# Choice of DMA queue for the projection blocks' DRAM round trip: the first key block is issued from the scalar engine instead of the sync engine

A Trainium2 kernel in raw Bass, reviewed for correctness before it was run.

## The reference

~~~python
import numpy as np
import jax
import jax.numpy as jnp
def _softmax(x, axis=-1):
    return jax.nn.softmax(x, axis=axis)
def _gelu(x):
    return jax.nn.gelu(x, approximate=True)
def _silu(x):
    return jax.nn.silu(x)
def _sigmoid(x):
    return jax.nn.sigmoid(x)
def _layernorm(x, axis=-1, eps=1e-05):
    m = jnp.mean(x, axis=axis, keepdims=True)
    v = jnp.var(x, axis=axis, keepdims=True)
    return (x - m) / jnp.sqrt(v + eps)
def _scatter_add(tgt, idx, src, axis=0):
    return tgt.at[idx].add(src)
def _segment_sum(src, seg, n):
    return jax.ops.segment_sum(src, seg, n)
kernel_name = 'mk_xattn_ffn_d1_seqx_r4_bd3beb'
def setup_inputs(seed: int=0):
    np.random.seed(seed)
    _w = jnp.asarray
    def _rec_inputs():
        import jax
        import jax.numpy as jnp
        _rk = jax.random.key(seed)
        x = 7.22e-05 + 1 * jax.random.normal(jax.random.fold_in(_rk, 1), (2, 512, 256), jnp.float32)
        _lenS = 512 - jax.random.randint(jax.random.fold_in(_rk, 7), (2,), 0, max(1, 512 // 4) + 1, jnp.int32)
        _lenS2 = 1024 - jax.random.randint(jax.random.fold_in(_rk, 8), (2,), 0, max(1, 1024 // 4) + 1, jnp.int32)
        _ctx_1024P = jax.random.normal(jax.random.fold_in(_rk, 11), (2, 16, 256), jnp.float32)
        _ctx_1024c = jax.random.dirichlet(jax.random.fold_in(_rk, 511), 0.3 * jnp.ones((16,), jnp.float32), (2, 1024))
        _ctx_1024t = jnp.einsum('bsk,bkd->bsd', _ctx_1024c, _ctx_1024P)
        _ctx_1024t = _ctx_1024t * jax.lax.rsqrt(jnp.mean(jnp.square(_ctx_1024t)) + 1e-12) * 0.953939
        ctx_1024 = 4.13588e-05 + 0.999923 * (_ctx_1024t + 0.3 * jax.random.normal(jax.random.fold_in(_rk, 611), (2, 1024, 256), jnp.float32))
        return (x, ctx_1024)
    x, ctx_1024 = _rec_inputs()
    def _L0_xattn_setup():
        import jax, jax.numpy as jnp
        import numpy as np
        B, S, E, H = (4, 512, 256, 16)
        D = E // H
        key = jax.random.key(seed)
        ks = jax.random.split(key, 12)
        s_in = 1.0 / np.sqrt(E)
        inp = {'query': jax.random.normal(ks[0], (B, S, E), jnp.float32), 'key': jax.random.normal(ks[1], (B, S, E), jnp.float32), 'value': jax.random.normal(ks[2], (B, S, E), jnp.float32), 'Wq': jax.random.normal(ks[3], (H, E, D), jnp.float32) * s_in, 'bq': jax.random.normal(ks[4], (H, D), jnp.float32) * s_in, 'Wk': jax.random.normal(ks[5], (H, E, D), jnp.float32) * s_in, 'bk': jax.random.normal(ks[6], (H, D), jnp.float32) * s_in, 'Wv': jax.random.normal(ks[7], (H, E, D), jnp.float32) * s_in, 'bv': jax.random.normal(ks[8], (H, D), jnp.float32) * s_in, 'Wo': jax.random.normal(ks[9], (E, E), jnp.float32) * s_in, 'bo': jax.random.normal(ks[10], (E,), jnp.float32) * s_in}
        return inp
    _L0_xattn_all = _L0_xattn_setup()
    _L0_xattn_in = {k: v for k, v in _L0_xattn_all.items() if k in ('Wq', 'bq', 'Wk', 'bk', 'Wv', 'bv', 'Wo', 'bo')}
    del _L0_xattn_all
    def _L0_ffn_setup():
        import math
        import jax, jax.numpy as jnp
        import numpy as np
        TOP_K = 2
        _GELU_C = math.sqrt(2.0 / math.pi)
        def gelu_new(x):
            return 0.5 * x * (1.0 + jnp.tanh(_GELU_C * (x + 0.044715 * x * x * x)))
        key = jax.random.key(seed)
        ks = jax.random.split(key, 6)
        B, T, C, E, H = (2, 512, 256, 8, 1024)
        s_in = 1.0 / math.sqrt(C)
        s_hid = 1.0 / math.sqrt(H)
        return {'x': jax.random.normal(ks[0], (B, T, C), dtype=jnp.float32), 'router_w': jax.random.normal(ks[1], (E, C), dtype=jnp.float32) * s_in, 'w_fc': jax.random.normal(ks[2], (E, C, H), dtype=jnp.float32) * s_in, 'b_fc': jax.random.normal(ks[3], (E, H), dtype=jnp.float32) * 0.02, 'w_proj': jax.random.normal(ks[4], (E, H, C), dtype=jnp.float32) * s_hid, 'b_proj': jax.random.normal(ks[5], (E, C), dtype=jnp.float32) * 0.02}
    _L0_ffn_all = _L0_ffn_setup()
    _L0_ffn_in = {k: v for k, v in _L0_ffn_all.items() if k in ('router_w', 'w_fc', 'b_fc', 'w_proj', 'b_proj')}
    del _L0_ffn_all
    return {'x': x, 'ctx_1024': ctx_1024, 'L0_xattn_Wq': _L0_xattn_in['Wq'], 'L0_xattn_bq': _L0_xattn_in['bq'], 'L0_xattn_Wk': _L0_xattn_in['Wk'], 'L0_xattn_bk': _L0_xattn_in['bk'], 'L0_xattn_Wv': _L0_xattn_in['Wv'], 'L0_xattn_bv': _L0_xattn_in['bv'], 'L0_xattn_Wo': _L0_xattn_in['Wo'], 'L0_xattn_bo': _L0_xattn_in['bo'], 'L0_ffn_router_w': _L0_ffn_in['router_w'], 'L0_ffn_w_fc': _L0_ffn_in['w_fc'], 'L0_ffn_b_fc': _L0_ffn_in['b_fc'], 'L0_ffn_w_proj': _L0_ffn_in['w_proj'], 'L0_ffn_b_proj': _L0_ffn_in['b_proj']}
def reference(x, ctx_1024, L0_xattn_Wq, L0_xattn_bq, L0_xattn_Wk, L0_xattn_bk, L0_xattn_Wv, L0_xattn_bv, L0_xattn_Wo, L0_xattn_bo, L0_ffn_router_w, L0_ffn_w_fc, L0_ffn_b_fc, L0_ffn_w_proj, L0_ffn_b_proj):
    import jax
    import jax.numpy as jnp
    def _L0_xattn_ref(query, key, value, Wq, bq, Wk, bk, Wv, bv, Wo, bo):
        import jax, jax.numpy as jnp
        import numpy as np
        B, S, E, H = (4, 512, 256, 16)
        D = E // H
        q = jnp.einsum('bse,hed->bhsd', query, Wq) + bq[None, :, None, :]
        k = jnp.einsum('bse,hed->bhsd', key, Wk) + bk[None, :, None, :]
        v = jnp.einsum('bse,hed->bhsd', value, Wv) + bv[None, :, None, :]
        scale = 1.0 / jnp.sqrt(jnp.asarray(D, q.dtype))
        scores = jnp.einsum('bhsd,bhtd->bhst', q, k) * scale
        weights = jax.nn.softmax(scores, axis=-1)
        attn = jnp.einsum('bhst,bhtd->bhsd', weights, v)
        x = attn.transpose(0, 2, 1, 3).reshape(query.shape[0], query.shape[1], -1)
        return x @ Wo + bo
    def _L0_ffn_ref(x, router_w, w_fc, b_fc, w_proj, b_proj):
        import math
        import jax, jax.numpy as jnp
        import numpy as np
        TOP_K = 2
        _GELU_C = math.sqrt(2.0 / math.pi)
        def gelu_new(x):
            return 0.5 * x * (1.0 + jnp.tanh(_GELU_C * (x + 0.044715 * x * x * x)))
        B, T, C = x.shape
        E = router_w.shape[0]
        N = B * T
        xf = x.reshape(N, C)
        logits = xf @ router_w.T
        probs = jax.nn.softmax(logits, axis=-1)
        topk_probs, topk_idx = jax.lax.top_k(probs, TOP_K)
        topk_probs = topk_probs / jnp.sum(topk_probs, axis=-1, keepdims=True)
        combine = jnp.zeros((N, E), dtype=x.dtype).at[jnp.arange(N)[:, None], topk_idx].add(topk_probs)
        h = gelu_new(jnp.einsum('nc,ech->neh', xf, w_fc) + b_fc)
        out = jnp.einsum('neh,ehc->nec', h, w_proj) + b_proj
        y = jnp.einsum('nec,ne->nc', out, combine)
        return y.reshape(B, T, C)
    x = x + _L0_xattn_ref(_layernorm(x, axis=-1), ctx_1024, ctx_1024, L0_xattn_Wq, L0_xattn_bq, L0_xattn_Wk, L0_xattn_bk, L0_xattn_Wv, L0_xattn_bv, L0_xattn_Wo, L0_xattn_bo)
    x = x + _L0_ffn_ref(_layernorm(x, axis=-1), L0_ffn_router_w, L0_ffn_w_fc, L0_ffn_b_fc, L0_ffn_w_proj, L0_ffn_b_proj)
    return x
_drawn_inputs = setup_inputs
def setup_inputs(seed=0):
    import zlib
    import numpy as np
    out = dict(_drawn_inputs(seed))
    spreads = {}
    factors = {'L0_xattn_bk': 8.0, 'L0_ffn_b_fc': 6.806, 'L0_ffn_b_proj': 4.464}
    for name, (base, spread) in spreads.items():
        noise = np.random.default_rng([zlib.crc32(name.encode()), seed]).standard_normal(out[name].shape)
        drawn = base * np.exp(spread * noise) if base else spread * noise
        out[name] = jnp.asarray(drawn.astype(out[name].dtype))
    for name, factor in factors.items():
        out[name] = (out[name] * factor).astype(out[name].dtype)
    return out
~~~

## The kernel before

This version passed the check below.

Parts that the change does not touch are left out, as marked.

~~~python
from contextlib import ExitStack
import numpy as np
import concourse.bass as bass
from concourse import mybir
F32 = mybir.dt.float32
BF16 = mybir.dt.bfloat16
U32 = mybir.dt.uint32
I32 = mybir.dt.int32
ALU = mybir.AluOpType
ACT = mybir.ActivationFunctionType
AX_X = mybir.AxisListType.X
P = 128
BANK = 512
EPS = 1e-5
PART_PAIRS = [(0, 0), (0, 1), (0, 2), (1, 0), (1, 1), (2, 0)]
class Lane:
    def __init__(self, sem):
        self.sem = sem
        self.count = 0
        self.program = []
        self.passed = {}
    def do(self, fn):
        self.program.append(fn)
    def done(self, fn):
        self.count += 1
        self.program.append(lambda e: fn(e).then_inc(self.sem, 1))
        return (self.sem, self.count)
    def dma(self, fn, sem):
        sem.count += 16
        self.program.append(lambda e: fn(e).then_inc(sem.sem, 16))
        return (sem.sem, sem.count)
    def wait(self, *tokens):
        for sem, value in tokens:
# ... lines 34 to 36 left out
    def step(self, fn):
        token = self.done(fn)
        self.wait(token)
        return token
    def emit(self, engine):
        for fn in self.program:
# ... lines 43 to 47 left out
def xattn_moe_block(nc, x, ctx_t, wq, bq, wk, bk, wv, bv, wo, bo, router_t, w1, w_proj, b_proj, out):
    N, E = x.shape
    T = ctx_t.shape[1]
    B = 2
    S, TB = N // B, T // B
    H, D = 16, 16
    NE, HID, _ = w_proj.shape
    EC = E // P
    NT = N // P
    TT = T // P
    ST = S // P
    KT = TB // P
    HG = 4
    NG = H // HG
    HPM = P // D
    NPART = 3
    STACK = D * len(PART_PAIRS)
    HC = HID // P
    SCALE = 1.0 / np.sqrt(D)
    TOKEN = E + NE
    ROW = TOKEN + 8
    TOP = 2
    SLOTS = TOP * N // P + NE - 1
    ctx = ExitStack()
    with ctx:
        def sb(name, shape, dt=F32):
            return ctx.enter_context(nc.sbuf_tensor(name, shape, dt))
        def sem(name):
            return ctx.enter_context(nc.semaphore(name))
        x_sb = sb("x_sb", [P, NT, E])
        xn = sb("xn", [P, NT, ROW])
        xT = sb("xT", [P, EC, N])
        ctx_p = sb("ctx_p", [P, EC * T])
        ctxT = ctx_p[:, :].rearrange("p (c t) -> p c t", c=EC)
        prob = ctx_p[:, :].rearrange("p (r h s) -> p r h s", r=2, h=HG)
        wq_sb, wk_sb, wv_sb, wo_sb = (sb(n, [P, EC, E]) for n in ("wq_sb", "wk_sb", "wv_sb", "wo_sb"))
        bq_sb, bk_sb = sb("bq_sb", [P, EC]), sb("bk_sb", [P, EC])
        bv_sb, bo_sb = sb("bv_sb", [P, E]), sb("bo_sb", [P, E])
        k_stack = sb("k_stack", [P, B, H, TB], BF16)
        q_stack = sb("q_stack", [P, H, N], BF16)
        v_ones = sb("v_ones", [P, TT, H, 2 * D])
        parts = sb("parts", [P, 2, NPART, 1024], BF16)
# ... lines 90 to 94 left out
        stats = sb("stats", [P, NT, 6])
        mv = sb("mv", [P, NT, 2])
        rstd = sb("rstd", [P, NT])
        mx_half = sb("mx_half", [P, 2, HG * ST, 2])
        neg_f = sb("neg_f", [P, 2, HG * ST])
        neg_p = sb("neg_p", [P, ST, NPART, HG], BF16)
        negT = sb("negT", [NPART * HG, 2, S], BF16)
        oT = rest[:, 1, 0:S]
        rsum = sb("rsum", [P, ST * HG])
        keys = k_stack[:, :, :, :].rearrange("p b h t -> p (b h t)").bitcast(F32)
        w_pr_sb = keys[:, 0:NE * HC * E]
        W1 = EC * HID + HC
        vflat = v_ones[:, :, :, :].rearrange("p t h d -> p (t h d)")
        W1_BUFS = vflat.shape[1] // W1
        w1_sb = [vflat[:, r * W1:(r + 1) * W1] for r in range(W1_BUFS)]
        qflat = q_stack[:, :, :].rearrange("p h t -> p (h t)").bitcast(F32)
        X_BUFS = 3
        sizes = [ROW] * X_BUFS + [E] * 2 + [HC * P] * 2 + [E] * 2
        starts = [sum(sizes[:n]) for n in range(len(sizes))]
        assert starts[-1] + sizes[-1] <= qflat.shape[1]
        pieces = [qflat[:, a:a + n] for a, n in zip(starts, sizes)]
        row_sb, pieces = pieces[:X_BUFS], pieces[X_BUFS:]
        rowT = [v.rearrange("p (c t) -> p c t", c=EC) for v in pieces[0:2]]
        hidT = [v.rearrange("p (c t) -> p c t", c=HC) for v in pieces[2:4]]
        y_sb = pieces[4:6]
        b_pr_sb = sb("b_pr_sb", [NE, E])
        spare = parts[:, :, :, :].rearrange("p r a t -> p (r a t)").bitcast(F32)
        used = 0
        def late(shape, dt=F32):
            nonlocal used
            n = int(np.prod(shape[1:]))
            view = spare[:, used:used + n]
            used += n
            view = view if dt == F32 else view.bitcast(dt)
            axes = "abcd"[:len(shape) - 1]
            return view.rearrange(f"p ({' '.join(axes)}) -> p {' '.join(axes)}", **dict(zip(axes, shape[1:])))
        router_sb = sb("router_sb", [P, EC, NE])
        logit = late([P, NT, NE])
        gate = late([P, NT, NE])
        red = late([P, NT])
        top8 = late([P, NT, 8])
        idx8 = late([P, NT, 8], U32)
        idxf = late([P, NT, 2])
        iota_e = late([P, NE])
        hot = late([P, 2, NT, NE])
        chosen = late([P, NT, NE // 2]).rearrange("p i e -> p (i e)").bitcast(BF16).rearrange(
            "p (i e) -> p i e", i=NT)
        before = late([P, B + 1, NE])
        place = late([P, NT, NE])
        picked = late([P, NT, NE])
        slot_f = late([P, TOP, NT])
        slot = late([P, TOP, NT], U32)
        count = late([P, NE])
        first = late([P, NE])
        sel = late([P, SLOTS, NE])
        row_f = late([P, SLOTS])
        row0 = late([P, SLOTS], I32)
        multiples = late([P, NE, NT])
        over = late([P, NE, NT])
        tiles = late([P, NE])
        ends = late([P, NE])
        upto = late([P, NE, NE])
        upto_t = late([P, NE, NE])
        number = late([P, SLOTS, NE])
        passed = late([P, SLOTS, NE + 1])
        mine = late([P, SLOTS, NE])
        expert_f = late([P, SLOTS])
        expert = late([P, SLOTS], I32)
        earlier = sb("earlier", [P, P], BF16)
        ones = sb("ones", [P, P], BF16)
        blank = late([P, ROW])
        token_i = late([P, NT + 1], I32)
        wt = sb("wt", [P, X_BUFS, NE])
        weight = sb("weight", [P, X_BUFS])
        token_u = sb("token_u", [P, X_BUFS], U32)
        combT = rest[0:NE, 0, :]
        ps = ctx.enter_context(nc.psum_tensor("ps", [P, 8, BANK], F32))
        ST_BANKS, MAX_BANKS, O_BANK, MISC = (0, 1, 2), (3, 4, 5), 6, 7
        pe, dve, act, pool, sp = (Lane(sem("s_" + n)) for n in ("pe", "dve", "act", "pool", "sp"))
        def dsem(name):
            return DmaCount(sem(name))
        d_x, d_wk, d_wq, d_wv, d_misc = (dsem(n) for n in ("d_x", "d_wk", "d_wq", "d_wv", "d_misc"))
        d_blank, d_pr, d_sent, d_y0, d_add = (dsem(n) for n in ("d_blank", "d_pr", "d_sent", "d_y0", "d_add"))
        d_w1 = [dsem(f"d_w1_{r}") for r in range(W1_BUFS)]
        d_row = [dsem(f"d_row{r}") for r in range(X_BUFS)]
        d_ctx = [dsem(f"d_ctx{b}") for b in range(B)]
        cv = ctx_t.rearrange("(c p) t -> p c t", p=P)
        def w2(w):
            return w.rearrange("(c p) n -> p c n", p=P)
        got_x = sp.dma(lambda e: e.dma_start(x_sb[:, :, :], x.rearrange("(i p) e -> p i e", p=P)), d_x)
        got_wq = [act.dma(lambda e: e.dma_start(wq_sb[:, :, :], w2(wq)), d_wq),
                  act.dma(lambda e: e.dma_start(bq_sb[:, :], bq), d_wq)][-1]
        got_wk = [sp.dma(lambda e: e.dma_start(wk_sb[:, :, :], w2(wk)), d_wk),
                  sp.dma(lambda e: e.dma_start(bk_sb[:, :], bk), d_wk)][-1]
        got_ctx = [sp.dma(lambda e: e.dma_start(ctxT[:, :, 0:TB], cv[:, :, 0:TB]), d_ctx[0])]
        got_ctx.append(sp.dma(lambda e: e.dma_start(ctxT[:, :, TB:T], cv[:, :, TB:T]), d_ctx[1]))
        got_wv = sp.dma(lambda e: e.dma_start(wv_sb[:, :, :], w2(wv)), d_wv)
        for dst, src in ((wo_sb[:, :, :], w2(wo)),
                         (bv_sb[:, :], bv.partition_broadcast(P)), (bo_sb[:, :], bo.partition_broadcast(P)),
                         (router_sb[:, :, :], w2(router_t)), (b_pr_sb[:, :], b_proj)):
            got_misc = sp.dma(lambda e, d=dst, s=src: e.dma_start(d, s), d_misc)
        pool.step(lambda e: e.memset(eps_sb[:, :], EPS))
        for m in (ident, ident_b):
            pool.step(lambda e, m=m: e.memset(m[:, :], 0.0))
            made_ident = pool.step(lambda e, m=m: e.affine_select(
                out=m[:, :], in_=m[:, :], compare_op=ALU.not_equal, fill=1.0, base=0,
                pattern=[[-1, P]], channel_multiplier=1))
        pair_of_ones = float(np.array([0x3F803F80], np.uint32).view(np.float32)[0])
        made_key_ones = pool.step(lambda e: e.memset(
            k_stack[STACK:STACK + NPART, :, :, :].rearrange("p b h t -> p (b h t)").bitcast(F32), pair_of_ones))
        made_v_ones = pool.step(lambda e: e.memset(v_ones[:, :, :, D:2 * D], 1.0))
        free = {bank: [] for bank in range(8)}
        def batch_tiles(b):
            return range(b * ST, (b + 1) * ST)
        def preload(func):
            act.wait(made_ident)
            act.step(lambda e: e.activation(unused[:, :], eps_sb[:, :], func))
        def row_statistics(i, src, ready):
            dve.wait(*ready)
            dve.step(lambda e: e.bn_stats(stats[:, i, :], src[:, i, :]))
            stats_made[i] = dve.done(lambda e: e.bn_aggr(mv[:, i, :], stats[:, i, :]))
        def deviations(b):
            act.wait(*[stats_made[i] for i in batch_tiles(b)], made_ident)
            rs = rstd[:, b * ST:(b + 1) * ST]
            std = act.done(lambda e: e.activation(rs, mv[:, b * ST:(b + 1) * ST, 1], ACT.Sqrt, bias=eps_sb[:, :]))
            dve.wait(std)
            dve.step(lambda e: e.reciprocal(rs, rs))
        stats_made = {}
        def layernorm(b, src, ready):
            for i in batch_tiles(b):
                row_statistics(i, src, ready[i])
            deviations(b)
            return {i: dve.done(lambda e, i=i: e.tensor_scalar(
                xn[:, i, 0:E], src[:, i, :], mv[:, i, 0:1], rstd[:, i:i + 1], ALU.subtract, ALU.mult))
                for i in batch_tiles(b)}
        def transpose_half(b, c, ready, bank, eng):
            pe.wait(*free[bank], made_ident)
            for j, i in enumerate(batch_tiles(b)):
                pe.wait(ready[i])
                last = pe.done(lambda e, j=j, i=i: e.transpose(
                    ps[:, bank, j * P:(j + 1) * P], xn[:, i, c * P:(c + 1) * P], ident[:, :]))
            eng.wait(last)
            dst = xT[:, c, b * S:(b + 1) * S]
            if eng is act:
                t = act.done(lambda e: e.activation(dst, ps[:, bank, :], ACT.Copy))
            else:
                t = dve.done(lambda e: e.tensor_copy(dst, ps[:, bank, :]))
            free[bank] = [t]
            return t
        d_parts = [dsem("d_parts0"), dsem("d_parts1")]
        d_stack = [dsem(f"d_stack{n}") for n in range(EC * (B + 1))]
        part_rows = [nc.dram_tensor(f"part_rows{n}", [NPART, P, 1024], BF16, kind="Internal").ap()
                     for n in range(EC * (B + 1))]
        parts_read = [None, None]
        blocks = 0
        def project(w, bias, src, cols, m, ready, banks, stack, third):
            nonlocal blocks
            slot = blocks
            r = slot % 2
            blocks += 1
            for n in range(2):
                pe.wait(*ready[n], *free[banks[n]])
                for c in range(EC):
                    last = pe.done(lambda e, n=n, c=c: e.matmul(
                        ps[:, banks[n], :], w[:, c, m * P:(m + 1) * P],
                        src[:, c, cols + n * BANK:cols + (n + 1) * BANK], start=c == 0, stop=c == EC - 1))
                yield 3
            block = ps[:, banks[0]:banks[0] + 2, :].rearrange("p a b -> p (a b)")
            act.wait(last)
            if parts_read[r]:
                act.wait(parts_read[r])
            p1 = act.done(lambda e: e.activation(parts[:, r, 0, :], block, ACT.Identity, bias=bias[:, m:m + 1]))
            yield 2
            dve.wait(p1)
            left = dve.done(lambda e: e.scalar_tensor_tensor(
                rest[:, r, :], block, bias[:, m:m + 1], parts[:, r, 0, :], ALU.add, ALU.subtract))
            free[banks[0]] = free[banks[1]] = [left]
            act.wait(left)
            p2 = act.done(lambda e: e.activation(parts[:, r, 1, :], rest[:, r, :], ACT.Copy))
            third.wait(p2)
            if third is pool:
                third.wait(left)
            p3 = third.step(lambda e: e.tensor_tensor(
                parts[:, r, 2, :], rest[:, r, :], parts[:, r, 1, :], ALU.subtract))
            sp.wait(p1, p2, p3)
            kept = sp.dma(lambda e: e.dma_start(
                part_rows[slot].rearrange("a (d h) t -> (d h) a t", d=D), parts[:, r, :, :]), d_parts[r])
            parts_read[r] = kept
            sp.wait(kept)
            stack(part_rows[slot].rearrange("a (d h) t -> (a d) h t", d=D), m, d_stack[slot])
        k_ready, q_ready = {}, {}
        def fill(dst, src, first, m, done):
            return sp.dma(lambda e: e.dma_start(
                dst[first:first + src.shape[0], m * HPM:(m + 1) * HPM, :], src), done)
        def k_block(b, m, banks, third):
            def stack(src, m, done):
                for at, n in ((0, 3), (3, 2), (5, 1)):
                    k_ready[b, m] = fill(k_stack[:, b, :, :], src[0:D * n], D * at, m, done)
            return project(wk_sb, bk_sb, ctxT, b * TB, m, [[got_wk, got_ctx[b]]] * 2, banks, stack, third)
        def q_block(m, banks, third):
            def stack(src, m, done):
                for g, (part, _) in enumerate(PART_PAIRS):
                    q_ready[m] = fill(q_stack, src[D * part:D * (part + 1)], D * g, m, done)
            return project(wq_sb, bq_sb, xT, 0, m, [[got_wq] + made for made in xT_made], banks, stack, third)
        def v_tile(t, bank):
            pe.wait(got_wv, *free[bank])
            for c in range(EC):
                last = pe.done(lambda e, c=c: e.matmul(
                    ps[:, bank, 0:E], ctxT[:, c, t * P:(t + 1) * P], wv_sb[:, c, :], start=c == 0, stop=c == EC - 1))
            act.wait(last)
            v_made[t] = act.done(lambda e: e.activation(
                v_ones[:, t, :, 0:D], ps[:, bank, 0:E].rearrange("p (h d) -> p h d", h=H), ACT.Copy))
            free[bank] = [v_made[t]]
        v_made = {}
        preload(ACT.Sqrt)
        normed = {}
        for b in range(B):
            normed.update(layernorm(b, x_sb, [[got_x]] * NT))
        xT_made = [[transpose_half(b, c, normed, 3 + 2 * b + c, act if c else dve) for c in range(EC)]
                   for b in range(B)]
        act.wait(got_wq)
        for _ in q_block(0, (0, 1), dve):
            pass
        act.wait(got_wk)
        for _ in k_block(0, 0, (2, 3), dve):
            pass
        def filler():
            for _ in k_block(0, 1, (0, 1), pool):
                pass
            for t in range(TT // 2):
                v_tile(t, 2 + t % 4)
            yield from q_block(1, (6, 7), pool)
            yield from k_block(1, 0, (0, 1), pool)
            yield from k_block(1, 1, (6, 7), pool)
            for t in range(TT // 2, TT):
                v_tile(t, t % 3)
                yield 3
        groups = B * NG
        units = [(g, hh, i, n) for g in range(groups) for hh in range(HG) for i in range(ST) for n in range(TB // BANK)]
        per_group = len(units) // groups
        LEAD = per_group + 3 * per_group // 8
        emitted = 0
        neg_made, negT_ready = {}, {}
        d_neg = [dsem(f"d_neg{n}") for n in range(3)]
        def heads(g):
            return [HG * (g % NG) + hh for hh in range(HG)]
        def max_unit():
            nonlocal emitted
            g, hh, i, n = units[emitted]
            b, h = g // NG, heads(g)[hh]
            bank = MAX_BANKS[emitted % len(MAX_BANKS)]
            pe.wait(k_ready[b, h // HPM], q_ready[h // HPM], *free[bank])
            q0 = b * S + i * P
            made = pe.done(lambda e: e.matmul(ps[:, bank, :], q_stack[0:STACK, h, q0:q0 + P],
                                              k_stack[0:STACK, b, h, n * BANK:(n + 1) * BANK], start=True, stop=True))
            dve.wait(made)
            t = dve.done(lambda e: e.tensor_reduce(mx_half[:, g % 2, hh * ST + i, n:n + 1], ps[:, bank, :],
                                                   AX_X, ALU.max))
            free[bank] = [t]
            emitted += 1
            if emitted % per_group == 0:
                negate(g, t)
        def negate(g, last_max):
            r = g % 2
            nf = neg_f[:, r, :]
            dve.wait(last_max)
            dve.step(lambda e: e.tensor_reduce(nf, mx_half[:, r, :, :], AX_X, ALU.max, negate=True))
            if g >= 1:
                dve.wait(neg_transposed[g - 1])
            for part in range(NPART):
                view = neg_p[:, :, part, :].rearrange("p i h -> p h i")
                src = nf.rearrange("p (h i) -> p h i", h=HG)
                t = dve.step(lambda e, v=view, s=src: e.tensor_copy(v, s))
                if part < NPART - 1:
                    dve.step(lambda e, v=view, s=src: e.tensor_tensor(s, s, v, ALU.subtract))
            neg_made[g] = t
        neg_transposed = {}
        def spread_max(g):
            r = g % 2
            bankT = ps[0:NPART * HG, MISC, 0:S // 2].bitcast(BF16)
            pe.wait(neg_made[g], made_ident, *free[MISC])
            for i in range(ST):
                t = pe.done(lambda e, i=i: e.transpose(
                    bankT[:, i * P:(i + 1) * P], neg_p[:, i, :, :].rearrange("p a h -> p (a h)"), ident_b[:, :]))
            neg_transposed[g] = t
            act.wait(t)
            if g >= 2:
                act.wait(negT_ready[g - 2])
            moved = act.done(lambda e: e.activation(negT[:, r, :], bankT, ACT.Copy))
            free[MISC] = [moved]
            eng = sp if g else act
            eng.wait(moved)
            b = g // NG
            for hh, h in enumerate(heads(g)):
                negT_ready[g] = eng.dma(lambda e, hh=hh, h=h: e.dma_start(
                    q_stack[STACK:STACK + NPART, h, b * S:(b + 1) * S], negT[hh:NPART * HG:HG, r, :]), d_neg[1 + r if g else 0])
        exp_done = {}
        pv_done = {}
        turn = 0
        def score_heads(step, first_head, n):
            nonlocal turn
            g, j = step // KT, step % KT
            b = g // NG
            banks = ST_BANKS if emitted < len(units) else ST_BANKS + MAX_BANKS[:1]
            at = turn * n % len(banks)
            turn += 1
            pe.wait(made_key_ones, negT_ready[g], *[t for bank in banks[at:at + n] for t in free[bank]])
            for a in range(n):
                h = heads(g)[first_head + a]
                made = pe.done(lambda e, a=a, h=h: e.matmul(
                    ps[:, banks[at + a], :], k_stack[0:STACK + NPART, b, h, j * P:(j + 1) * P],
                    q_stack[0:STACK + NPART, h, b * S:(b + 1) * S], start=True, stop=True))
            act.wait(made)
            if step >= 2:
                act.wait(pv_done[step - 2])
            t = act.done(lambda e: e.activation(
                prob[:, step % 2, first_head:first_head + n, :], ps[:, banks[at]:banks[at] + n, :],
                ACT.Exp, scale=float(SCALE)))
            for bank in banks[at:at + n]:
                free[bank] = [t]
            exp_done[step] = t
        def weighted_values(step):
            g, j = step // KT, step % KT
            b = g // NG
            pe.wait(v_made[b * KT + j], made_v_ones, exp_done[step])
            if j == 0:
                pe.wait(*free[O_BANK])
            for hh, h in enumerate(heads(g)):
                t = pe.done(lambda e, hh=hh, h=h: e.matmul(
                    ps[2 * D * hh:2 * D * (hh + 1), O_BANK, :], v_ones[:, b * KT + j, h, :],
                    prob[:, step % 2, hh, :], start=j == 0, stop=j == KT - 1))
            pv_done[step] = t
            if j == KT - 1:
                act.wait(t)
                act.wait(oT_read[g - 1] if g else made_consts)
                o_moved[g] = act.done(lambda e: e.activation(oT, ps[:, O_BANK, :], ACT.Copy))
                free[O_BANK] = [o_moved[g]]
        oT_read, o_moved, attn_made = {}, {}, {}
        def normalise(g):
            b = g // NG
            pe.wait(o_moved[g], *free[MISC])
            for i in range(ST):
                t = pe.done(lambda e, i=i: e.transpose(
                    ps[:, MISC, i * P:(i + 1) * P], oT[:, i * P:(i + 1) * P], ident[:, :]))
            oT_read[g] = t
            rows = ps[:, MISC, :].rearrange("p (i h d) -> p i h d", i=ST, h=HG)
            h0 = HG * (g % NG) * D
            dst = xn[:, b * ST:(b + 1) * ST, h0:h0 + HG * D].rearrange("p i (h d) -> p i h d", h=HG)
            rs = rsum[:, :].rearrange("p (i h) -> p i h", i=ST)
            dve.wait(t)
            dve.step(lambda e: e.reciprocal(rs, rows[:, :, :, D]))
            a = dve.done(lambda e: e.tensor_tensor(
                dst, rows[:, :, :, 0:D], rs.unsqueeze(3).to_broadcast([P, ST, HG, D]), ALU.mult))
            free[MISC] = [a]
            pool.wait(got_misc, a)
            cols = xn[:, b * ST:(b + 1) * ST, h0:h0 + HG * D]
            attn_made[g] = pool.step(lambda e: e.tensor_tensor(
                cols, cols, bv_sb[:, h0:h0 + HG * D].unsqueeze(1).to_broadcast([P, ST, HG * D]), ALU.add))
        x1_made, h2_made, y_made = {}, {}, {}
        sent = None
        y_rows = out.rearrange("(i p) e -> i p e", p=P)
        def experts_of(b, t):
            return t[:, b * ST:(b + 1) * ST]
        def spread(t, n=NE):
            return t.unsqueeze(2).to_broadcast([P, ST, n])
        def after_attention(b, banks):
            nonlocal sent
            tiles_b = slice(b * ST, (b + 1) * ST)
            turned = [None, None]
            for c in range(EC):
                ready = attn_made[b * NG + (c + 1) * NG // EC - 1]
                turned[c] = transpose_half(b, c, {i: ready for i in batch_tiles(b)}, banks[c % len(banks)], act)
                yield
                for n in range(ST // 2):
                    bank = banks[n % len(banks)]
                    pe.wait(*free[bank], turned[c])
                    for a in range(2):
                        i = b * ST + 2 * n + a
                        last = pe.done(lambda e, i=i, a=a, bank=bank, c=c: e.matmul(
                            ps[:, bank, a * E:(a + 1) * E], xT[:, c, i * P:(i + 1) * P], wo_sb[:, c, :],
                            start=True, stop=True))
                    i = b * ST + 2 * n
# ... lines 477 to 498 left out
            for c in range(EC):
                turned[c] = transpose_half(b, c, h2_made, banks[c % len(banks)], act)
                yield
            bank = banks[0]
            pe.wait(*turned, *free[bank], got_misc)
            for i in range(ST):
                for c in range(EC):
                    last = pe.done(lambda e, i=i, c=c, bank=bank: e.matmul(
                        ps[:, bank, i * NE:(i + 1) * NE], xT[:, c, (b * ST + i) * P:(b * ST + i + 1) * P],
                        router_sb[:, c, :], start=c == 0, stop=c == EC - 1))
            lg = ps[:, bank, 0:ST * NE].rearrange("p (i e) -> p i e", i=ST)
# ... lines 510 to 538 left out
            chose = dve.done(lambda e: e.tensor_tensor(
                chosen[:, tiles_b, :], hot[:, 0, tiles_b, :], hot[:, 1, tiles_b, :], ALU.add))
            bank = banks[-1]
            pe.wait(chose, made_consts, *free[bank])
            rank = ps[:, bank, 0:ST * NE].rearrange("p (i e) -> p i e", i=ST)
# ... lines 544 to 576 left out
            for i in batch_tiles(b):
                for a in range(TOP):
                    sent = pool.dma(lambda e, i=i, a=a: e.indirect_dma_start(
                        out=rows_dram, out_offset=bass.IndirectOffsetOnAxis(ap=slot[:, a, i:i + 1], axis=0),
                        in_=xn[:, i, :], in_offset=None), d_sent)
            yield
            bank = banks[0]
            pe.wait(comb_made, *free[bank])
            for n, i in enumerate(batch_tiles(b)):
# ... lines 586 to 592 left out
            for n in range(ST // 2):
                bank = banks[(1 + n) % len(banks)]
                pe.wait(combT_made, *free[bank])
                for a in range(2):
# ... lines 597 to 622 left out
        def find_rows():
            nonlocal tiles_known
            dve.done(lambda e: e.tensor_tensor(mine[:, :, :], passed[:, :, 0:NE], passed[:, :, 1:NE + 1], ALU.subtract))
            dve.step(lambda e: e.tensor_tensor(first[:, :], ends[:, :], tiles[:, :], ALU.subtract))
            dve.step(lambda e: e.tensor_tensor(sel[:, :, :], mine[:, :, :],
                                               first[:, :].unsqueeze(1).to_broadcast(wide), ALU.mult))
            dve.step(lambda e: e.tensor_reduce(row_f[:, :], sel[:, :, :], AX_X, ALU.add))
            dve.step(lambda e: e.tensor_tensor(row_f[:, :], number[:, :, 0], row_f[:, :], ALU.subtract))
# ... lines 631 to 640 left out
        assert emitted == LEAD
        pool.wait(*k_ready.values(), *q_ready.values())
        for k in range(NE):
            pool.step(lambda e, k=k: e.memset(iota_e[:, k:k + 1], float(k)))
# ... lines 645 to 649 left out
        for m in (upto, earlier, ones):
            pool.step(lambda e, m=m: e.memset(m[:, :], 1.0))
        pool.step(lambda e: e.affine_select(out=upto[:, :, :], in_=upto[:, :, :], compare_op=ALU.is_ge, fill=0.0,
                                            base=0, pattern=[[1, NE], [-1, NE]], channel_multiplier=0))
        pool.step(lambda e: e.affine_select(out=earlier[:, :], in_=earlier[:, :], compare_op=ALU.is_ge, fill=0.0,
                                            base=-1, pattern=[[1, P]], channel_multiplier=-1))
        pool.step(lambda e: e.memset(passed[:, :, 0:1], 1.0))
# ... lines 657 to 659 left out
        rows_dram = nc.dram_tensor("rows_dram", [NE * N, ROW], F32, kind="Internal").ap()
        pool.dma(lambda e: e.dma_start(y_rows[NT], blank[:, 0:E]), d_blank)
        blank_rows = rows_dram.rearrange("(n j p) r -> n p j r", p=P, j=NT // 4)
        pool.wait(got_misc, *normed.values())
        for i in range(NT):
            x_bo = pool.step(lambda e, i=i: e.tensor_tensor(x_sb[:, i, :], x_sb[:, i, :], bo_sb[:, :], ALU.add))
        def lay_blanks(n):
            nonlocal blanked
            blanked = pool.dma(lambda e: e.dma_start(
                blank_rows[n], blank[:, :].unsqueeze(1).to_broadcast([P, NT // 4, ROW])), d_blank)
        blanked = None
# ... lines 671 to 702 left out
        for i in batch_tiles(0):
            sp.wait(y_made[i])
            sp.dma(lambda e, i=i: e.dma_start(y_rows[i], x_sb[:, i, :]), d_y0)
        pr = w_proj.rearrange("x (c p) n -> x p c n", p=P)
        for b in range(B):
            sp.wait(pv_done[(b + 1) * NG * KT - 1])
            for x_ in range(b * NE // B, (b + 1) * NE // B):
                w_pr_got = sp.dma(lambda e, x_=x_: e.dma_start(
                    w_pr_sb[:, x_ * HC * E:(x_ + 1) * HC * E].rearrange("p (c n) -> p c n", c=HC), pr[x_]), d_pr)
        for _ in later:
# ... lines 713 to 715 left out
        attention_free = [pv_done[groups * KT - 1], exp_done[groups * KT - 1]]
        sp.wait(expert_known, *attention_free)
        def fetch_first_layer(j):
            r = j % W1_BUFS
            if j >= W1_BUFS:
                sp.wait(w1_used[j - W1_BUFS])
            def start(e):
                which = e.value_load(expert[0:1, j:j + 1], min_val=0, max_val=NE - 1)
                return e.dma_start(w1_sb[r], w1[bass.ds(which, 1), :, :].rearrange("a p n -> p (a n)"))
            w1_got[j] = sp.dma(start, d_w1[r])
        def fetch_rows(j):
            x_ = j % X_BUFS
            sp.wait(sent, tiles_known)
            if j >= X_BUFS:
                sp.wait(*rows_used[j - X_BUFS])
            def start(e):
                at = e.value_load(row0[0:1, j:j + 1], min_val=0, max_val=(NE * NT - 1) * P)
                return e.dma_start(row_sb[x_], rows_dram[bass.ds(at, P), :])
            row_got[j] = sp.dma(start, d_row[x_])
        def turn_rows(j):
            x_, a = j % X_BUFS, j % 2
# ... lines 737 to 754 left out
        def first_layer(j):
# ... lines 756 to 762 left out
            for n in range(2):
# ... lines 764 to 772 left out
                for q in range(HC // 2):
                    c2 = n * (HC // 2) + q
                    t = act.done(lambda e, q=q, c2=c2, bank=bank: e.activation(
                        hidT[a][:, c2, :], ps[:, bank, q * P:(q + 1) * P], ACT.Gelu_apprx_tanh,
                        bias=w1_sb[r][:, EC * HID + c2:EC * HID + c2 + 1]))
                free[bank] = [t]
            w1_used[j] = t
            return t
        def second_layer(j, made):
            a = j % 2
            bank = 4 + a
            pe.wait(made, w_pr_got, *free[bank])
            for c2 in range(HC):
                last = pe.done(lambda e, c2=c2: e.matmul(
# ... lines 787 to 796 left out
            if j >= 1:
                pool.wait(y_sent[j - 1])
            y_sent[j] = pool.dma(lambda e: e.indirect_dma_start(
                out=out, out_offset=bass.IndirectOffsetOnAxis(ap=token_u[:, j % X_BUFS:j % X_BUFS + 1], axis=0),
                in_=y_sb[a], in_offset=None, compute_op=ALU.add), d_add)
# ... lines 802 to 807 left out
        for i in batch_tiles(1):
            sp.wait(y_made[i])
            y_kept = sp.dma(lambda e, i=i: e.dma_start(y_rows[i], x_sb[:, i, :]), d_y0)
        fetch_first_layer(2)
        turn_rows(0)
# ... lines 813 to 823 left out
        pool.wait(y_sent[SLOTS - 1])
        sp.wait(y_kept, blanked, y_sent[SLOTS - 1])
        block = ctx.enter_context(nc.Block())
        block.sync(lambda e: sp.emit(e))
        block.gpsimd(lambda e: pool.emit(e))
        block.scalar(lambda e: act.emit(e))
        block.vector(lambda e: dve.emit(e))
        block.tensor(lambda e: pe.emit(e))
def kernel(x, ctx_1024, L0_xattn_Wq, L0_xattn_bq, L0_xattn_Wk, L0_xattn_bk, L0_xattn_Wv, L0_xattn_bv,
# ... lines 833 to 835 left out
    def columns(w):
        w = np.asarray(w)
        return w.transpose(1, 0, 2).reshape(w.shape[1], -1)
    x = np.asarray(x)
    w_fc, b_fc = np.asarray(L0_ffn_w_fc), np.asarray(L0_ffn_b_fc)
# ... lines 841 to 844 left out
    def by_dim(w):
        w = np.asarray(w)
        return w.reshape(2, 8, -1, w.shape[-1]).transpose(2, 0, 3, 1)
    arrays = {
        "x": x.reshape(-1, x.shape[-1]),
# ... lines 850 to 860 left out
    ins = [nc.dram_tensor(k, v.shape, mybir.dt.from_np(v.dtype), kind="ExternalInput").ap() for k, v in arrays.items()]
    tokens, features = arrays["in_x"].shape
    out = nc.dram_tensor("out_y", (tokens + P, features), F32, kind="ExternalOutput").ap()
    xattn_moe_block(nc, *ins, out)
    r = run_bass_kernel_spmd(nc, [arrays], core_ids=[0])
    return r.results[0]["out_y"][:tokens].reshape(x.shape)
~~~

## The change

Each projected q or k block is split into three bf16 parts, written to a DRAM scratch and read back in stacked form. All of that traffic used to be issued from the sync engine, so the first key block queued behind the first query block and its completion wait. The change gives `project`, `fill`, `k_block` and `q_block` a queue argument and issues the first key block from the scalar engine. The two round trips that gate the first score matmuls can then overlap.

~~~diff
--- before.py
+++ after.py
@@ -246,9 +246,9 @@
         part_rows = [nc.dram_tensor(f"part_rows{n}", [NPART, P, 1024], BF16, kind="Internal").ap()
                      for n in range(EC * (B + 1))]
         parts_read = [None, None]
         blocks = 0
-        def project(w, bias, src, cols, m, ready, banks, stack, third):
+        def project(w, bias, src, cols, m, ready, banks, stack, third, queue):
             nonlocal blocks
             slot = blocks
             r = slot % 2
             blocks += 1
@@ -275,28 +275,28 @@
             if third is pool:
                 third.wait(left)
             p3 = third.step(lambda e: e.tensor_tensor(
                 parts[:, r, 2, :], rest[:, r, :], parts[:, r, 1, :], ALU.subtract))
-            sp.wait(p1, p2, p3)
-            kept = sp.dma(lambda e: e.dma_start(
+            queue.wait(p1, p2, p3)
+            kept = queue.dma(lambda e: e.dma_start(
                 part_rows[slot].rearrange("a (d h) t -> (d h) a t", d=D), parts[:, r, :, :]), d_parts[r])
             parts_read[r] = kept
-            sp.wait(kept)
+            queue.wait(kept)
             stack(part_rows[slot].rearrange("a (d h) t -> (a d) h t", d=D), m, d_stack[slot])
         k_ready, q_ready = {}, {}
-        def fill(dst, src, first, m, done):
-            return sp.dma(lambda e: e.dma_start(
+        def fill(queue, dst, src, first, m, done):
+            return queue.dma(lambda e: e.dma_start(
                 dst[first:first + src.shape[0], m * HPM:(m + 1) * HPM, :], src), done)
-        def k_block(b, m, banks, third):
+        def k_block(b, m, banks, third, queue=sp):
             def stack(src, m, done):
                 for at, n in ((0, 3), (3, 2), (5, 1)):
-                    k_ready[b, m] = fill(k_stack[:, b, :, :], src[0:D * n], D * at, m, done)
-            return project(wk_sb, bk_sb, ctxT, b * TB, m, [[got_wk, got_ctx[b]]] * 2, banks, stack, third)
-        def q_block(m, banks, third):
+                    k_ready[b, m] = fill(queue, k_stack[:, b, :, :], src[0:D * n], D * at, m, done)
+            return project(wk_sb, bk_sb, ctxT, b * TB, m, [[got_wk, got_ctx[b]]] * 2, banks, stack, third, queue)
+        def q_block(m, banks, third, queue=sp):
             def stack(src, m, done):
                 for g, (part, _) in enumerate(PART_PAIRS):
-                    q_ready[m] = fill(q_stack, src[D * part:D * (part + 1)], D * g, m, done)
-            return project(wq_sb, bq_sb, xT, 0, m, [[got_wq] + made for made in xT_made], banks, stack, third)
+                    q_ready[m] = fill(queue, q_stack, src[D * part:D * (part + 1)], D * g, m, done)
+            return project(wq_sb, bq_sb, xT, 0, m, [[got_wq] + made for made in xT_made], banks, stack, third, queue)
         def v_tile(t, bank):
             pe.wait(got_wv, *free[bank])
             for c in range(EC):
                 last = pe.done(lambda e, c=c: e.matmul(
@@ -315,9 +315,9 @@
         act.wait(got_wq)
         for _ in q_block(0, (0, 1), dve):
             pass
         act.wait(got_wk)
-        for _ in k_block(0, 0, (2, 3), dve):
+        for _ in k_block(0, 0, (2, 3), dve, act):
             pass
         def filler():
             for _ in k_block(0, 1, (0, 1), pool):
                 pass
~~~

## The check

The check is the build for the chip, then a run in the instruction-level simulator with its race detector on. The run must end, and the outputs must be finite and agree with the reference within bounds. The ways it can end:

A. it passes
B. a data race: two accesses to the same memory (SBUF, PSUM or DRAM) that nothing orders, a PSUM bank conflict among them
C. a semaphore race: a wait that different increments can meet, or an increment or clear that is not ordered with a wait and can change what the wait sees
D. deadlock or hang: instructions wait on each other for ever, whether the build finds the cycle, the simulator stops, or the run times out
E. NaN or inf turns up in an output or on the way
F. wrong values: finite, but they differ from the reference by more than the check allows
G. a read of memory that was never written or still holds another tile's data, or an access out of bounds
H. the build refuses the kernel: no space, an operand or instruction that the hardware rules do not allow, or a check of the builder such as low-precision accumulation
I. the chip stops the program with an error

## The review, before the run

**Which blocks move.** `blocks` numbers the projections: slot 0 `q_block(0)`, 1 `k_block(0,0)`, 2 `k_block(0,1)`, 3 `q_block(1)`, 4 `k_block(1,0)`, 5 `k_block(1,1)`. Only slot 1 passes `act`; the others keep `queue=sp`. With `r = slot % 2`, slots 1, 3 and 5 share `parts[:, 1]`, `rest[:, 1]` and `d_parts[1]`.

**Semaphore `d_parts[1]`, the riskiest place.** It is now raised from two queues: ACT to 16 in slot 1, then SP to 32 in slot 3 and 48 in slot 5.
- The wait for 16 is ACT's `queue.wait(kept)`. The later `act.wait(parts_read[r])` asks the same of the same lane.
- SP issues slot 3's DMA after `queue.wait(p1, p2, p3)`. That p1 is an ACT instruction placed after ACT's wait for 16. The second increment is therefore ordered after the first has landed and been seen.
- SP's wait for 32 needs both increments, and slot 5's cannot come early: its p1 follows ACT's wait for 32.
- No two DMAs on this semaphore are in flight together, so the partial-count hazard that the Trainium skill's DMA page describes cannot arise.

What remains is a possible rule of one queue per semaphore. `d_neg` keeps its ACT transfer apart from the SP ones (`d_neg[1 + r if g else 0]`), which hints at caution. No page or line shown states such a rule for ordered increments.

**Semaphore `d_stack[1]`.** Three fills from ACT raise it to 48, and `k_ready[0, 0]` holds the last token, 48. Only the full total is waited for, and only one queue raises it.

**`parts[:, 1]` reuse.** The slot 1 DMA reads it after ACT has waited for p1, p2 (its own semaphore) and p3 (DVE). The next writer is slot 3's p1 on ACT, after ACT's wait for `kept`. The Pool write of part 2 follows p2 of slot 3. Safe.

**`rest[:, 1]` reuse.** DVE writes it in slot 3 after p1 of slot 3. The earlier readers, p2 and p3 of slot 1, were already waited for by DVE through `third.wait(p2)` and `step`. Safe.

**DRAM `part_rows[1]`.** The write and the read-back are both issued by ACT with `queue.wait(kept)` between them. Each slot has its own tensor. Safe.

**`k_stack`.** The fills write partitions 0–95, while the Pool memset of ones covers 96–98. PE waits for `k_ready[0, 0]` in `max_unit` before reading. The later overwrite through `w_pr_sb` waits for `pv_done`, a PE token from after that wait, so losing SP program order loses no edge.

**Late views over `parts`.** Pool waits for `*k_ready.values(), *q_ready.values()` first. The ACT fills were issued after ACT saw `kept`, so the read of `parts` is covered too.

**Deadlock.** ACT now blocks on p3 of slot 1. DVE reaches it after left and p3 of slot 0 and left of slot 1, needing only p1 and p2 from ACT, all earlier in ACT's order. ACT then blocks on its own DMA, which has no further dependency. SP's slot 0 needs only slot 0 tokens. There is no cycle.

**Build and binding.** Both callers of `project` pass the new argument, and both visible `fill` calls carry the queue. The default `queue=sp` is evaluated after `sp` exists. `slot`, `r` and `queue` are locals of each call, so the deferred lambdas keep their values. ACT already issues DMAs for `wq` and for the first `negT`. These transfers are bf16 to bf16 with no cast or accumulate, which a hardware queue accepts. The outgoing copy is 128 × 3 runs, far below the descriptor limit.

**Numerics, PSUM and yields.** Values, banks, `free` lists and yield counts are unchanged, so `emitted == LEAD` still holds.

Least trust: `d_parts[1]` raised by both the ACT and SP queues.

Chances: A 0.76, B 0.04, C 0.10, D 0.03, E 0.01, F 0.01, G 0.01, H 0.03, I 0.01.

Forecast: A.

## The result

The version passed the check.

## Which parts matter

Each of these was run through the same check:

- the change without its part at lines 319 to 319 (from `for _ in k_block(0, 0, (2, 3), dve):`) of the kernel before: passed the check

## Why

The change makes ACT, not SP, issue the DRAM write and the three read-backs of one block: `for _ in k_block(0, 0, (2, 3), dve, act):`. Projections take `slot` in program order, so this is slot 1, with `r = slot % 2` equal to 1.

The riskiest place is `d_parts[1]`. It is raised by ACT in slot 1 (to 16), then by SP in slot 3 (to 32) and slot 5 (to 48). Two DMAs in flight on this semaphore would be unsafe, because it is waited for after each DMA and a later DMA's partial count can satisfy an earlier wait, as the Trainium skill's page "DMA: Bandwidth & Descriptors" explains.

A chain of waits prevents that here:
- ACT runs `queue.wait(kept)` for 16 in slot 1.
- ACT's p1 of slot 3 comes after that wait in ACT's own program.
- SP runs `queue.wait(p1, p2, p3)` before it issues slot 3's write, so the second increment starts only after the first has fully arrived.
- Slot 5 repeats the pattern through `act.wait(parts_read[r])`, with 32.

Slots 0 and 1 can now be in flight together from two queues, and parity gives them different semaphores, `d_parts[0]` and `d_parts[1]`. One shared semaphore would have been the small slip: slot 0's wait for 16 could have been met partly by slot 1's engines (not run).

The DRAM scratch `part_rows[1]` is written and read by the same queue, with the wait for `kept` between. The change moves the wait, the write, the second wait and the fills together. Had `fill` kept `sp.dma` while the waits moved to ACT, SP would have read rows that nothing ordered after the write (not run). Had `sp.wait(p1, p2, p3)` stayed on SP, ACT's write could have read `parts` before DVE's p3 was done (not run).

The stacked keys are counted on `d_stack[1]`, which only ACT raises: 16, 32, 48. `k_ready[b, m]` keeps the last token, 48, so PE waits for all three fills before it reads partitions 0 to 95. The later `w_pr_sb` load over the same bytes waits for `pv_done`, a PE token behind that wait, so it never needed SP's program order.

ACT now stops at slot 1's p3, which DVE makes from p1 and p2. ACT issues both earlier in its own order. It then waits only for its own DMA, so there is no cycle.

The version without the part at line 319 also passed. Every block then takes the default `queue=sp`, so that run shows the new arguments alone are harmless. The full version passed with the race detector on, so moving the block, including raising `d_parts[1]` from two queues in this ordered way, was accepted.

The runs do not show which single wait is indispensable, since none was removed. They also do not show whether the overlap saves time.

## On a chip

The pass gives no timing: the Trainium skill's page "DMA: Bandwidth & Descriptors" says DMAs issued from SP and ACT run on the same 16 engines, so the gain is limited to issue time and to waits no longer served one after the other. ACT also stands still while it waits for `kept`, as the code shows, and nothing shown measures that on a chip.

## The review in hindsight

The forecast was right. The deciding step was the count on `d_parts[1]`: "That p1 is an ACT instruction placed after ACT's wait for 16. The second increment is therefore ordered after the first has landed and been seen." It turned a suspicious sharing of one semaphore by two queues into an ordered sequence of 16, 32, 48.

The review left a remainder of doubt, "a possible rule of one queue per semaphore", and gave C a chance of 0.10. The full run settles this, as far as this check goes, for increments ordered as they are here. The separate `d_neg` semaphores were only a hint, and the review rightly did not treat them as a rule.

One small gap is that the descriptor count covered the outgoing copy alone. The fills go through the same queue: the largest writes 48 rows of 8 heads, at most 384 runs of 1024 elements, also far below the limit.

## What to carry to other kernels

When a DMA moves to another issuing engine, check that its input waits move with it, and that the engine which issues the dependent read-back still waits for its completion first. For a semaphore then raised from two queues and waited for after each DMA, write out the counts and find the wait that makes each increment start only after the previous one has fully arrived. Also look for later code that relied on the old queue's program order, and check that a token still covers it.
